# A change to a kernel

A Trainium2 kernel in Tile for eight cores. Each change is traced through the code before it is run; then its result is given, and at the end why.

## The inputs

From the reference program:

~~~python
kernel_name = 'mk_seq_preln_d2_jaxref_r8_4b84d8'
~~~

The reference program's inputs, by name, type and shape, before any split over the cores:

~~~text
L0_attn_in_features: bfloat16 [16, 256, 128]
L0_attn_Wq: bfloat16 [128, 128]
L0_attn_Wk: bfloat16 [128, 128]
L0_attn_Wv: bfloat16 [128, 128]
L0_attn_Wo: bfloat16 [128, 128]
L0_ffn_router_w: bfloat16 [128, 8]
L0_ffn_router_b: bfloat16 [8]
L0_ffn_w1: bfloat16 [8, 128, 512]
L0_ffn_b1: bfloat16 [8, 512]
L0_ffn_w2: bfloat16 [8, 512, 128]
L0_ffn_b2: bfloat16 [8, 128]
L1_attn_wq: bfloat16 [64, 128]
L1_attn_wk: bfloat16 [64, 128]
L1_attn_wv: bfloat16 [64, 128]
L1_attn_wo: bfloat16 [128, 64]
L1_ffn_w_gate: bfloat16 [128, 8]
L1_ffn_b_gate: bfloat16 [8]
L1_ffn_W1: bfloat16 [8, 128, 512]
L1_ffn_b1: bfloat16 [8, 512]
L1_ffn_W2: bfloat16 [8, 512, 128]
L1_ffn_b2: bfloat16 [8, 128]
~~~

## The kernel

This version passes the check below.

~~~python
import contextlib
import math
from concourse import bass, mybir
from concourse.masks import make_identity
BF = mybir.dt.bfloat16
F32 = mybir.dt.float32
OP = mybir.AluOpType
AF = mybir.ActivationFunctionType
AX = mybir.AxisListType
EPS = 1e-5
STAGES = ("prep_w", "pre0", "prep_e", "prep_l1", "heads0", "route0", "ffn0", "at_pre", "at_g", "at_post", "route1", "ffn1", "send")
BIAS = {(n, i): 2000 * (3 - i) for n in STAGES for i in range(4)}
WINDOW = 0
GOOD = 0x41800000
FILLEND = 21000
PSUM_LEN = {"g": 3, "b": 3, "op": 1, "y": 1}
SB_LEN = {"ht": 8, "pt": 6}
HOP = {"PE": 200, "ACT": 180, "DVE": 170, "POOL": 200}
SAME = {"PE": 0, "ACT": 140, "DVE": 60, "POOL": 80}
WARM = 5500
SWITCH = 108
class Buf:
    def __init__(self, make, tag=None):
        self.make, self.tag, self.tile, self.users, self.turn = make, tag, None, [], None
    def __call__(self):
        if self.tile is None:
            self.tile = self.make()
        return self.tile
class Op:
    def __init__(self, eng, emit, r, w, bias, at):
        self.eng, self.emit, self.bias, self.at = eng, emit, bias, at
        self.deps, self.succ, self.bufs = set(), [], []
        self.start = self.end = self.on = None
        self.rows = 128
        self.keys = (r, w)
class Plan:
    def __init__(self):
        self.ops, self.wr, self.rd = [], {}, {}
    def op(self, eng, emit, r=(), w=(), bias=0, at=0):
        o = Op(eng, emit, r, w, bias, at)
        for k in r:
            o.deps.update(self.wr.get(k, ()))
            self.rd.setdefault(k, []).append(o)
        for k in w:
            o.deps.update(self.wr.get(k, ()))
            o.deps.update(x for x in self.rd.get(k, ()) if x is not o)
            self.wr.setdefault(k, []).append(o)
        o.deps.discard(o)
        for k in list(r) + list(w):
            b = k[0] if isinstance(k, tuple) else k
            if isinstance(b, Buf) and b not in o.bufs:
                o.bufs.append(b)
                b.users.append(o)
        for d in o.deps:
            d.succ.append(o)
        self.ops.append(o)
        return o
    def order(self, window):
        lens = {**PSUM_LEN, **SB_LEN}
        cp = {}
        for o in reversed(self.ops):
            cp[o] = min(o.eng.values()) + max((cp[q] + 100 for q in o.succ), default=0)
        prio = {o: cp[o] + o.bias for o in self.ops}
        free = {e: 0 for e in ("PE", "ACT", "DVE", "POOL")}
        turns = {t: [] for t in lens}
        left = {o: len(o.deps) for o in self.ops}
        ready = [o for o in self.ops if not left[o]]
        out = []
        rows = 128
        while ready:
            cand = []
            for o in ready:
                base = o.at
                ok = True
                for b in o.bufs:
                    if b.tag in lens and b.turn is None:
                        n = len(turns[b.tag]) - lens[b.tag]
                        if n >= 0:
                            for u in turns[b.tag][n].users:
                                if u.end is None:
                                    ok = False
                                    break
                                base = max(base, u.end + HOP[u.on])
                    if not ok:
                        break
                if not ok:
                    continue
                best = None
                for e, d in o.eng.items():
                    t = max(base, free[e])
                    for q in o.deps:
                        t = max(t, q.end + (SAME[e] if q.on == e else HOP[q.on]))
                    if e == "PE":
                        if o.rows != rows:
                            t += SWITCH
                        if t < WARM:
                            d = int(d * 1.62)
                    if best is None or t + d < best[0] + best[2]:
                        best = (t, e, d)
                cand.append((best, o))
            t0 = min(c[0][0] for c in cand)
            (t, e, d), o = max((c for c in cand if c[0][0] <= t0 + window), key=lambda c: (prio[c[1]], -c[0][0]))
            o.start, o.end, o.on = t, t + d, e
            free[e] = t + d
            if e == "PE":
                rows = o.rows
            for b in o.bufs:
                if b.tag in lens and b.turn is None:
                    b.turn = len(turns[b.tag])
                    turns[b.tag].append(b)
            ready.remove(o)
            out.append(o)
            for q in o.succ:
                left[q] -= 1
                if not left[q]:
                    ready.append(q)
        assert len(out) == len(self.ops)
        out.sort(key=lambda o: o.start)
        return out
def input_shard_spec():
    return {"L0_attn_in_features": (("core_a", "core_b", "hbm"), None, None)}
def kernel(tc, ins, outs):
    nc = tc.nc
    out = outs[0]
    V, S, P, T = nc.vector, nc.scalar, nc.gpsimd, nc.tensor
    with (
        tc.tile_pool(name="const", bufs=1) as cp,
        tc.tile_pool(name="work", bufs=2) as wp,
        tc.tile_pool(name="hp", bufs=8) as hp,
        tc.tile_pool(name="slow", bufs=1) as sp,
        tc.psum_pool(name="psum", bufs=1) as pp,
        tc.manual_schedule(),
    ):
        plan = Plan()
        cur = [0]
        stage = [""]
        uid = [0]
        def ps(tag, shape, dt=F32):
            uid[0] += 1
            n = f"{tag}{uid[0]}"
            return Buf(lambda: pp.tile(shape, dt, name=n, tag=tag, bufs=PSUM_LEN[tag]), tag)
        def sb(shape, dt, name, tag=None):
            uid[0] += 1
            n = f"{name}_{uid[0]}"
            if tag:
                return Buf(lambda: hp.tile(shape, dt, name=n, tag=tag, bufs=SB_LEN[tag]), tag)
            return Buf(lambda: wp.tile(shape, dt, name=n, tag=n, bufs=1))
        def op(eng, emit, r=(), w=(), at=0):
            o = plan.op(eng, emit, r, w, BIAS.get((stage[0], cur[0]), 0), at)
            o.key = (stage[0], cur[0])
            return o
        def pe(ns, emit, r, w, at=0):
            return op({"PE": ns}, lambda e: emit(), r, w, at)
        def dve(ns, emit, r, w, at=0):
            return op({"DVE": ns}, lambda e: emit(), r, w, at)
        def act(ns, emit, r, w, at=0):
            return op({"ACT": ns}, lambda e: emit(), r, w, at)
        def pool(ns, emit, r, w, at=0):
            return op({"POOL": ns}, lambda e: emit(), r, w, at)
        def cp2(a_ns, d_ns, dst, src, r, w):
            def emit(e):
                if e == "ACT":
                    S.copy(out=dst(), in_=src())
                else:
                    V.tensor_copy(out=dst(), in_=src())
            return op({"ACT": a_ns, "DVE": d_ns}, emit, r, w)
        stuff = cp.tile([128, 128], BF, name="stuff")
        V.memset(stuff[:], 0.37)
        S.preload_act_table_set("natural_log_exp_and_others")
        xin = cp.tile([128, 2, 2, 128], BF, name="xin")
        xsrc = ins["L0_attn_in_features"][:, :, :].rearrange("s (b p) d -> p s b d", b=2)
        wqkvo = cp.tile([128, 4, 128], BF, name="wqkvo")
        def ldw(i):
            nc.sync.dma_start(out=wqkvo[:, i, :], in_=ins["L0_attn_" + ("Wq", "Wk", "Wv", "Wo")[i]][:, :])
        nc.sync.dma_start(out=xin[:, 0], in_=xsrc[:, 0])
        ldw(0)
        ldw(1)
        ldw(2)
        nc.sync.dma_start(out=xin[:, 1], in_=xsrc[:, 1])
        ldw(3)
        ident = cp.tile([128, 128], BF, name="ident")
        make_identity(nc, ident[:])
        cmask = cp.tile([128, 128], BF, name="cmask")
        P.memset(cmask[:], 3.0e38)
        P.affine_select(out=cmask[:], in_=cmask[:], compare_op=OP.is_ge, fill=0.0, base=0, pattern=[[1, 128]], channel_multiplier=-1)
        gm = cp.tile([128, 4], F32, name="gm")
        V.tensor_reduce(out=gm[:], in_=ident[:].rearrange("p (g j d) -> p j g d", g=4, j=4), axis=AX.XY, op=OP.add)
        idm = cp.tile([128, 4, 128], BF, name="idm")
        for j in range(4):
            S.activation(out=idm[:, j, :], in_=ident[:], func=AF.Copy, scale=gm[:, j:j + 1])
        idg = cp.tile([128, 4, 128], BF, name="idg")
        P.memset(idg[:], 0.0)
        for g in range(4):
            P.tensor_copy(out=idg[:, g, 32 * g:32 * g + 32], in_=ident[:, 32 * g:32 * g + 32])
        epst = cp.tile([128, 1], F32, name="epst")
        P.memset(epst[:], EPS)
        names = [
            dict(rw="L0_ffn_router_w", rb="L0_ffn_router_b", w1="L0_ffn_w1", b1="L0_ffn_b1", w2="L0_ffn_w2", b2="L0_ffn_b2"),
            dict(rw="L1_ffn_w_gate", rb="L1_ffn_b_gate", w1="L1_ffn_W1", b1="L1_ffn_b1", w2="L1_ffn_W2", b2="L1_ffn_b2"),
        ]
        W1, W0b, W1p, W2, B2, RW = [], [], [], [], [], []
        lw = cp.tile([128, 3, 128], BF, name="lw")
        P.memset(lw[64:128], 0.0)
        lwo = cp.tile([128, 128], BF, name="lwo")
        P.memset(lwo[:, 64:128], 0.0)
        for l in range(2):
            n = names[l]
            rw = cp.tile([128, 8], BF, name=f"rw{l}")
            rw0 = cp.tile([128, 8], BF, name=f"rw0_{l}")
            b2 = cp.tile([128, 128], BF, name=f"b2_{l}")
            P.memset(b2[:], 0.0)
            w1 = cp.tile([128, 8, 512], BF, name=f"w1_{l}")
            w0b = cp.tile([128, 8, 512], BF, name=f"w0b_{l}")
            w1p = cp.tile([128, 8, 512], BF, name=f"w1p_{l}")
            w2 = cp.tile([128, 8, 4, 128], BF, name=f"w2_{l}")
            P.memset(w0b[0:1].rearrange("p e h -> p (e h)").bitcast(F32), 0.0)
            P.memset(rw0[0:1], 0.0)
            for hh in range(2):
                es = slice(hh * 4, hh * 4 + 4)
                nc.sync.dma_start(out=w0b[1:128, es, :], in_=ins[n["w1"]][es, 0, :].unsqueeze(0).to_broadcast([127, 4, 512]))
                if hh == 0:
                    nc.sync.dma_start(out=rw[1:128], in_=ins[n["rw"]][1:128, :])
                    nc.sync.dma_start(out=rw0[1:128], in_=ins[n["rw"]][0:1, :].to_broadcast([127, 8]))
                    nc.sync.dma_start(out=rw[0:1], in_=ins[n["rb"]][:].unsqueeze(0))
                nc.sync.dma_start(out=w1[1:128, es, :], in_=ins[n["w1"]][es, 1:128, :].rearrange("e d h -> d e h"))
                nc.sync.dma_start(out=w1[0:1, es, :], in_=ins[n["b1"]][es, :].unsqueeze(0))
            nc.sync.dma_start(out=b2[0:8, :], in_=ins[n["b2"]][:, :])
            for hh in range(2):
                es = slice(hh * 4, hh * 4 + 4)
                nc.sync.dma_start(out=w2[:, es, :, :], in_=ins[n["w2"]][es, :, :].rearrange("e (p c) d -> p e c d", c=4))
            if l == 0:
                for i, nn in enumerate(("wq", "wk", "wv")):
                    nc.sync.dma_start(out=lw[0:64, i, :], in_=ins["L1_attn_" + nn][:, :])
                nc.sync.dma_start(out=lwo[:, 0:64], in_=ins["L1_attn_wo"][:, :])
            W1.append(w1); W0b.append(w0b); W1p.append(w1p); W2.append(w2); B2.append(b2); RW.append((rw, rw0))
        ones = cp.tile([128, 128], BF, name="ones")
        P.memset(ones[:], 1.0)
        base = cp.tile([128, 1], F32, name="base")
        P.memset(base[:], float(math.exp(1.0 / 8.0 ** 0.5)))
        neg1 = cp.tile([128, 1], F32, name="neg1")
        P.memset(neg1[:], -1.0)
        def slow(kTs, qm, vas, oT):
            n = cur[0]
            nb = len(kTs)
            qd = nc.dram_tensor(f"qd{n}", [128, 128], BF)
            kd = nc.dram_tensor(f"kd{n}", [128, nb, 128], BF)
            qs = sp.tile([128, 128], BF, name="qs", tag="qs")
            P.tensor_tensor(out=qs[:], in0=qm[:, 0, :], in1=qm[:, 1, :], op=OP.add)
            P.tensor_tensor(out=qs[:], in0=qs[:], in1=qm[:, 2, :], op=OP.add)
            P.tensor_tensor(out=qs[:], in0=qs[:], in1=qm[:, 3, :], op=OP.add)
            P.dma_start(out=qd[:, :], in_=qs[:])
            kt = sp.tile([128, 2, 128], BF, name="kt", tag="kt")
            for kb in range(nb):
                ks = sp.tile([128, 128], BF, name="ks", tag="ks")
                P.tensor_tensor(out=ks[:], in0=kTs[kb][:, 0, :], in1=kTs[kb][:, 1, :], op=OP.add)
                P.tensor_tensor(out=ks[:], in0=ks[:], in1=kTs[kb][:, 2, :], op=OP.add)
                P.tensor_tensor(out=ks[:], in0=ks[:], in1=kTs[kb][:, 3, :], op=OP.add)
                P.dma_start(out=kd[:, kb, :], in_=ks[:])
                for c in range(0, 128, 32):
                    P.dma_start(out=kt[:, kb, c:c + 32], in_=kd[c:c + 32, kb, :].rearrange("c k -> k c"))
            for hg in range(2):
                qb = sp.tile([128, 64, 128], BF, name="qb", tag="qb")
                P.dma_start(out=qb[:], in_=qd[hg * 64:hg * 64 + 64, :].unsqueeze(0).to_broadcast([128, 64, 128]))
                sc = sp.tile([128, 2, 8, 128], F32, name="sc", tag="ssc")
                tmp = sp.tile([128, 8, 128], F32, name="tmp", tag="tmp")
                m2 = sp.tile([2, 8, 128], F32, name="m2", tag="m2")
                big = qb[:].rearrange("p a q -> p (a q)").bitcast(F32).rearrange("p (i h q) -> p i h q", i=4, h=8)
                mx = big[0:1, 0:2]
                tm2 = big[:, 2]
                for kb in range(nb):
                    for d in range(8):
                        kv = kt[:, kb, hg * 64 + d:hg * 64 + 64:8].unsqueeze(2).to_broadcast([128, 8, 128])
                        P.tensor_tensor(out=(sc[:, kb] if d == 0 else tmp[:]), in0=qb[:, d::8, :], in1=kv, op=OP.mult)
                        if d:
                            P.tensor_tensor(out=sc[:, kb], in0=sc[:, kb], in1=tmp[:], op=OP.add)
                    if kb == nb - 1:
                        P.affine_select(out=sc[:, kb], in_=sc[:, kb], compare_op=OP.is_ge, fill=-1e30, base=0, pattern=[[0, 8], [1, 128]], channel_multiplier=-1)
                    P.tensor_reduce(out=(m2, tmp)[kb][0:1], in_=sc[:, kb], axis=AX.C, op=OP.max)
                if nb == 2:
                    P.dma_start(out=m2[1:2], in_=tmp[0:1])
                P.tensor_reduce(out=mx[:, 0], in_=m2[0:nb], axis=AX.C, op=OP.max)
                P.partition_broadcast(tmp[:].rearrange("p h q -> p (h q)"), mx[:, 0].rearrange("p h q -> p (h q)"))
                for kb in range(nb):
                    P.tensor_tensor(out=sc[:, kb], in0=sc[:, kb], in1=tmp[:], op=OP.subtract)
                    P.tensor_tensor(out=sc[:, kb].rearrange("p h q -> p (h q)"), in0=base[:].to_broadcast([128, 1024]), in1=sc[:, kb].rearrange("p h q -> p (h q)"), op=OP.pow)
                orow = sp.tile([1, 8, 128], BF, name="orow", tag="orow")
                for d in (8, 0, 1, 2, 3, 4, 5, 6, 7):
                    for kb in range(nb):
                        vv = vas[kb][:, hg * 8:hg * 8 + 8, d].unsqueeze(2).to_broadcast([128, 8, 128])
                        P.tensor_tensor(out=(tmp[:], tm2)[kb], in0=sc[:, kb], in1=vv, op=OP.mult)
                    if nb == 2:
                        P.tensor_tensor(out=tmp[:], in0=tmp[:], in1=tm2, op=OP.add)
                    P.tensor_reduce(out=mx[:, 0 if d == 8 else 1], in_=tmp[:], axis=AX.C, op=OP.add)
                    if d == 8:
                        P.tensor_tensor(out=mx[:, 0], in0=mx[:, 0], in1=neg1[0:1, :].unsqueeze(2).to_broadcast([1, 8, 128]), op=OP.pow)
                    else:
                        P.tensor_tensor(out=orow[:], in0=mx[:, 1], in1=mx[:, 0], op=OP.mult)
                        P.dma_start(out=oT[hg * 64 + d:hg * 64 + 64:8, :], in_=orow[:])
        wT = cp.tile([128, 2, 128], BF, name="wT")
        wkT = cp.tile([128, 4, 128], BF, name="wkT")
        wqT = cp.tile([128, 4, 128], BF, name="wqT")
        lwoT = cp.tile([128, 128], BF, name="lwoT")
        AB = cp.tile([128, 2, 128], BF, name="AB")
        RWp = [cp.tile([128, 2, 8], BF, name=f"rhl{l}") for l in range(2)]
        scale = float(1.0 / 8.0 ** 0.5)
        def flat(ap):
            return ap.rearrange("p a b -> p (a b)")
        def prep_w():
            for i, (dst, msk) in enumerate(((wqT, idm), (wkT, idg))):
                qp = ps("b", [128, 512])
                pe(265, lambda qp=qp, i=i, msk=msk: T.matmul(qp()[:], lhsT=wqkvo[:, i, :], rhs=flat(msk[:]), start=True, stop=True), [], [qp], 3050 + 300 * i)
                cp2(478, 598, lambda dst=dst: flat(dst[:]), lambda qp=qp: qp()[:], [qp], ["wqT" if i == 0 else "wkT"])
            for i in range(2):
                to = ps("b", [128, 128], BF)
                pe(66, lambda i=i, to=to: T.transpose(out=to()[:], in_=wqkvo[:, 2 + i, :], identity=ident[:]), [], [to], 4200 + 1500 * i)
                cp2(158, 131, lambda i=i: wT[:, i], lambda to=to: to()[:], [to], ["wT%d" % i])
        def prep_l1():
            tp = ps("g", [128, 128], BF)
            pe(66, lambda: T.transpose(out=tp()[:], in_=lwo[:], identity=ident[:]), [], [tp], 22000)
            cp2(158, 131, lambda: lwoT[:], lambda: tp()[:], [tp], ["lwoT"])
            ab = ps("g", [128, 2, 128])
            pe(66, lambda: T.matmul(ab()[:, 0, :], lhsT=lw[:, 0, :], rhs=lw[:, 1, :], start=True, stop=True), [], [(ab, 0)], 22000)
            cp2(158, 198, lambda: AB[:, 0, :], lambda: ab()[:, 0, :], [(ab, 0)], ["AB0"])
            pe(66, lambda: T.matmul(ab()[:, 1, :], lhsT=lw[:, 2, :], rhs=lwoT[:], start=True, stop=True), ["lwoT"], [(ab, 1)], 22000)
            dve(198, lambda: V.tensor_scalar(out=AB[:, 1, :], in0=ab()[:, 1, :], scalar1=float((3.0 / 64.0) ** 0.5), scalar2=None, op0=OP.mult), [(ab, 1)], ["AB1"])
        def prep_e(l):
            for e in range(8):
                for u in range(2):
                    def sub(eng, e=e, u=slice(256 * u, 256 * u + 256)):
                        (V if eng == "DVE" else P).tensor_tensor(out=W1p[l][:, e, u], in0=W1[l][:, e, u], in1=W0b[l][:, e, u], op=OP.subtract)
                    op({"POOL": 580, "DVE": 200} if l == 0 else {"POOL": 580}, sub, [], [("w1p", l, e)], (7000, 18800)[l] + 3200 * (e // 4))
            rw, rw0 = RW[l]
            rf = cp.tile([128, 8], F32, name=f"rf{l}")
            hl = RWp[l]
            t = (9000, 19000)[l]
            k = ("rf", l)
            pool(155, lambda: P.tensor_tensor(out=rf[:], in0=rw[:], in1=rw0[:], op=OP.subtract), [], [k], t)
            pool(130, lambda: P.tensor_copy(out=hl[:, 0, :], in_=rf[:]), [k], [("rw0", l)])
            pool(155, lambda: P.tensor_tensor(out=hl[:, 1, :], in0=rf[:], in1=hl[:, 0, :], op=OP.subtract), [k, ("rw0", l)], [("rw", l)])
        def ln(x, xk, ones_col, at=0):
            st, mv, rs, xh = sb([128, 6], F32, "st"), sb([128, 2], F32, "mv"), sb([128, 2], F32, "rs"), sb([128, 128], BF, "xh")
            lo = 1 if ones_col else 0
            if ones_col:
                pool(30, lambda: P.memset(xh()[:, 0:1], 1.0), [], [(xh, "one")])
            dve(202, lambda: V.bn_stats(out=st()[:], in_=x()), xk, [st], at)
            dve(75, lambda: V.bn_aggr(out=mv()[:], in_=st()[:]), [st], [mv])
            act(188, lambda: S.activation(out=rs()[:, 0:1], in_=mv()[:, 1:2], func=AF.Ln, bias=epst[:, 0:1]), [mv], [(rs, 0)])
            act(95, lambda: S.activation(out=rs()[:, 1:2], in_=rs()[:, 0:1], func=AF.Exp, scale=-0.5), [(rs, 0)], [(rs, 1)])
            dve(240, lambda: V.tensor_scalar(out=xh()[:, lo:], in0=x()[:, lo:], scalar1=mv()[:, 0:1], scalar2=rs()[:, 1:2], op0=OP.subtract, op1=OP.mult), [mv, (rs, 1)], [xh])
            return xh
        def tr(xh, extra=()):
            t = ps("g", [128, 128], BF)
            pe(66, lambda: T.transpose(out=t()[:], in_=xh()[:], identity=ident[:]), [xh, *extra], [t])
            xT = sb([128, 128], BF, "xT")
            cp2(158, 131, lambda: xT()[:], lambda: t()[:], [t], [xT])
            return xT
        def pre0(s, b):
            x0 = xin[:, s, b, :]
            xh = ln(lambda: x0, [], False, 2650 + 1400 * s)
            xT = tr(xh)
            kq = []
            for wn, wm in (("wkT", wkT), ("wqT", wqT)):
                qp = ps("g", [128, 512])
                def qmm(qp=qp, wm=wm):
                    for j in range(4):
                        T.matmul(qp()[:, 128 * j:128 * j + 128], lhsT=wm[:, j, :], rhs=xT()[:], start=True, stop=True)
                pe(264, qmm, [xT, wn], [qp])
                qm = sb([128, 4, 128], BF, "qm")
                cp2(478, 598, lambda qm=qm: flat(qm()[:]), lambda qp=qp: qp()[:], [qp], [qm])
                kq.append(qm)
            kT, qm = kq
            vp = ps("g", [128, 128])
            pe(66, lambda: T.matmul(vp()[:], lhsT=xT()[:], rhs=wT[:, 0, :], start=True, stop=True), [xT, "wT0"], [vp])
            va = sb([128, 16, 9], BF, "va")
            pool(71, lambda: P.memset(va()[:, :, 8:9], 1.0), [], [(va, "one")])
            cp2(190, 198, lambda: va()[:, :, 0:8], lambda: vp()[:].rearrange("p (h d) -> p h d", d=8), [vp], [va])
            return x0, kT, qm, va
        def heads0(b, x0, kTs, qm, vas):
            opb = ps("op", [128, 512])
            def ov():
                return opb()[:, 0:144].rearrange("p (h d) -> p h d", h=16)
            vk = list(vas) + [(v, "one") for v in vas]
            for g in range(4):
                for jj in range(1 + b):
                    sc = ps("b", [128, 512])
                    pt = sb([128, 4, 128], BF, "pt", "pt")
                    if b == 0:
                        pe(262, lambda sc=sc, g=g: T.matmul(sc()[:], lhsT=kTs[0]()[:, g, :], rhs=flat(qm()[:]), start=True, stop=True), [kTs[0], qm], [sc])
                    else:
                        def scm(sc=sc, g=g, jj=jj):
                            for kb in range(2):
                                T.matmul(sc()[:, 256 * kb:256 * kb + 256], lhsT=kTs[kb]()[:, g, :], rhs=flat(qm()[:, 2 * jj:2 * jj + 2, :]), start=True, stop=True)
                        pe(270, scm, [*kTs, qm], [sc])
                    act(478, lambda sc=sc, pt=pt: S.activation(out=flat(pt()[:]), in_=sc()[:], func=AF.Exp, scale=scale), [sc], [pt])
                    n = 4 if b == 0 else 2
                    def mask(eng, pt=pt, n=n):
                        dg = pt()[:, 4 - n:4, :]
                        if eng == "POOL":
                            P.affine_select(out=dg, in_=dg, compare_op=OP.is_ge, fill=0.0, base=0, pattern=[[0, n], [1, 128]], channel_multiplier=-1)
                        else:
                            V.tensor_tensor(out=dg, in0=dg, in1=cmask[:].unsqueeze(1).to_broadcast([128, n, 128]), op=OP.min)
                    op({"DVE": 335, "POOL": 650} if n == 4 else {"DVE": 202, "POOL": 351}, mask, [], [pt])
                    def av(pt=pt, g=g, jj=jj):
                        if b == 0:
                            for j in range(4):
                                T.matmul(ov()[:, 4 * g + j, :], lhsT=pt()[:, j, :], rhs=vas[0]()[:, 4 * g + j, :], start=True, stop=True)
                            return
                        for ji in range(2):
                            h = 4 * g + 2 * jj + ji
                            for kb in range(2):
                                T.matmul(ov()[:, h, :], lhsT=pt()[:, 2 * kb + ji, :], rhs=vas[kb]()[:, h, :], start=(kb == 0), stop=(kb == 1))
                    pe(130, av, [pt, *vk], [(opb, g, jj)])
            ok = [(opb, g, jj) for g in range(4) for jj in range(1 + b)]
            rc, w, fl, fs = sb([128, 16], F32, "rc"), sb([128, 16], BF, "w"), sb([1, 16], F32, "fl"), sb([1, 1], F32, "fs")
            dve(165, lambda: V.reciprocal(out=rc()[:], in_=ov()[:, :, 8]), ok, [rc])
            dve(85, lambda: V.tensor_tensor(out=w()[:], in0=ov()[:, :, 8], in1=rc()[:], op=OP.add), [rc], [w])
            pe(30, lambda: T.matmul(opb()[:, 200:216], lhsT=ones[:], rhs=w()[:], start=True, stop=True), [w], [(opb, "f")])
            dve(81, lambda: V.tensor_scalar(out=fl()[:], in0=opb()[0:1, 200:216], scalar1=1e20, scalar2=0.0, op0=OP.is_lt, op1=OP.add, accum_out=fs()[:]), [(opb, "f")], [fs])
            o = sb([128, 128], BF, "o")
            dve(202, lambda: V.tensor_tensor(out=o()[:].rearrange("p (h d) -> p h d", d=8), in0=ov()[:, :, 0:8], in1=rc()[:].unsqueeze(2).to_broadcast([128, 16, 8]), op=OP.mult), [rc, *ok], [o])
            oT = tr(o)
            bits = []
            k = cur[0]
            def load():
                bits.append(P.value_load(fs()[0:1, 0:1].bitcast(mybir.dt.int32)))
            def branch():
                cur[0] = k
                with tc.If(bits[0] != GOOD):
                    slow([t() for t in kTs], qm(), [t() for t in vas], oT())
            pool(300, load, [fs], ["bits%d" % k])
            pool(350, branch, ["bits%d" % k, *kTs, qm, *vk], [oT])
            wo = ps("g", [128, 128])
            pe(66, lambda: T.matmul(wo()[:], lhsT=oT()[:], rhs=wT[:, 1, :], start=True, stop=True), [oT, "wT1"], [wo])
            x1 = sb([128, 128], F32, "x1")
            dve(202, lambda: V.tensor_tensor(out=x1()[:], in0=wo()[:], in1=x0, op=OP.add), [wo], [x1])
            return x1
        def route(l, x):
            xh = ln(x, [x], True)
            xT = tr(xh, [(xh, "one")])
            lg = ps("g", [128, 8])
            def lmm():
                for i in range(2):
                    T.matmul(lg()[:], lhsT=xT()[:], rhs=RWp[l][:, i, :], start=(i == 0), stop=(i == 1))
            pe(60, lmm, [xT, ("rw0", l), ("rw", l)], [lg])
            nm, E, sm, gb, m8 = (sb([128, n], dt, nn) for n, dt, nn in ((1, F32, "nm"), (8, F32, "E"), (1, F32, "sm"), (128, BF, "gb"), (8, F32, "m8")))
            pool(70, lambda: P.memset(gb()[:, 8:], 0.0), [], [(gb, "pad")])
            dve(75, lambda: V.max(out=m8()[:], in_=lg()[:]), [lg], [m8])
            if l == 0:
                dve(70, lambda: V.tensor_scalar(out=nm()[:], in0=m8()[:, 0:1], scalar1=-1.0, scalar2=None, op0=OP.mult), [m8], [nm])
                act(151, lambda: S.activation(out=E()[:], in_=lg()[:], func=AF.Exp, bias=nm()[:]), [lg, nm], [E])
                dve(138, lambda: V.scalar_tensor_tensor(out=gb()[:, 0:8], in0=lg()[:], scalar=m8()[:, 1:2], in1=E()[:], op0=OP.is_ge, op1=OP.mult), [lg, m8, E], [gb])
                dve(77, lambda: V.tensor_reduce(out=sm()[:], in_=gb()[:, 0:8], axis=AX.X, op=OP.add), [gb], [sm])
            else:
                dve(133, lambda: V.tensor_scalar(out=gb()[:, 0:8], in0=lg()[:], scalar1=m8()[:, 0:1], scalar2=None, op0=OP.is_ge), [lg, m8], [gb])
                dve(70, lambda: V.tensor_scalar(out=nm()[:], in0=m8()[:, 0:1], scalar1=-1.0, scalar2=None, op0=OP.mult), [m8], [nm])
                act(240, lambda: S.activation(out=E()[:], in_=lg()[:], func=AF.Exp, bias=nm()[:], accum_out=sm()[:]), [lg, nm], [sm])
            rs = sb([128, 1], F32, "rsm")
            dve(75, lambda: V.reciprocal(out=rs()[:], in_=sm()[:]), [sm], [rs])
            xg = sb([128, 8, 128], BF, "xg")
            for ep in range(2):
                gp = ps("g", [128, 4, 128])
                def gmm(gp=gp, ep=ep):
                    for ei in range(4):
                        T.matmul(gp()[:, ei, :], lhsT=gb()[:, 4 * ep + ei:4 * ep + ei + 1].to_broadcast([128, 128]), rhs=ident[:], start=True, stop=True)
                pe(264, gmm, [gb], [gp])
                for lo, hi in (((0, 1), (1, 4)) if ep == 0 else ((0, 4),)):
                    n = hi - lo
                    dve(69 + 133 * n, lambda gp=gp, lo=lo, hi=hi, ep=ep: V.tensor_tensor(out=xg()[:, 4 * ep + lo:4 * ep + hi], in0=gp()[:, lo:hi], in1=xT()[:].unsqueeze(1).to_broadcast([128, hi - lo, 128]), op=OP.mult), [gp, xT], [(xg, 4 * ep + q) for q in range(lo, hi)])
            gt = ps("g", [128, 128], BF)
            pe(66, lambda: T.transpose(out=gt()[:], in_=gb()[:], identity=ident[:]), [gb, (gb, "pad")], [gt])
            gT = sb([128, 128], BF, "gT")
            cp2(158, 131, lambda: gT()[:], lambda: gt()[:], [gt], [gT])
            return x, xg, gT, rs
        def ffn(l, x, xg, gT, rs, obf=None):
            yp = ps("y", [128, 128])
            for e in range(8):
                hb = ps("b", [128, 512])
                def hmm(hb=hb, e=e):
                    for c in range(4):
                        T.matmul(hb()[:, c * 128:(c + 1) * 128], lhsT=W1p[l][:, e, c::4], rhs=xg()[:, e, :], start=True, stop=True)
                pe(264, hmm, [(xg, e), ("w1p", l, e)], [hb])
                ht = sb([128, 4, 128], BF, "ht", "ht")
                def relu(eng, hb=hb, ht=ht):
                    if eng == "ACT":
                        S.activation(out=flat(ht()[:]), in_=hb()[:], func=AF.Relu)
                    else:
                        V.tensor_scalar(out=flat(ht()[:]), in0=hb()[:], scalar1=0.0, scalar2=None, op0=OP.max)
                op({"ACT": 478, "DVE": 598}, relu, [hb], [ht])
                def ymm(ht=ht, e=e):
                    for c in range(4):
                        T.matmul(yp()[:], lhsT=ht()[:, c, :], rhs=W2[l][:, e, c, :], start=(e == 0 and c == 0), stop=(e == 7 and c == 3))
                if e == 4:
                    pe(66, lambda: T.matmul(yp()[:], lhsT=gT()[:], rhs=B2[l][:], start=False, stop=False), [gT], [yp])
                pe(264, ymm, [ht], [yp], (13500, 23500)[l])
            xo = sb([128, 128], F32, "xo") if obf is None else Buf(lambda: obf)
            dve(263, lambda: V.scalar_tensor_tensor(out=xo()[:], in0=yp()[:], scalar=rs()[:], in1=x()[:], op0=OP.mult, op1=OP.add), [yp, rs, x], [xo])
            return xo
        def at_pre(x):
            xh = ln(x, [x], False)
            xT = tr(xh)
            up = ps("g", [128, 128])
            pe(66, lambda: T.matmul(up()[:], lhsT=AB[:, 0, :], rhs=xT()[:], start=True, stop=True), [xT, "AB0"], [up])
            uT = sb([128, 128], BF, "uT")
            cp2(158, 198, lambda: uT()[:], lambda: up()[:], [up], [uT])
            return xh, uT
        def at_g(xhs):
            gp = ps("g", [128, 128])
            def gmm():
                for b in range(2):
                    T.matmul(gp()[:], lhsT=xhs[b]()[:], rhs=xhs[b]()[:], start=(b == 0), stop=(b == 1))
            pe(132, gmm, xhs, [gp])
            G = sb([128, 128], BF, "G")
            cp2(158, 198, lambda: G()[:], lambda: gp()[:], [gp], [G])
            tp = ps("g", [128, 128])
            pe(66, lambda: T.matmul(tp()[:], lhsT=G()[:], rhs=AB[:, 1, :], start=True, stop=True), [G, "AB1"], [tp])
            t1 = sb([128, 128], BF, "t1")
            cp2(158, 198, lambda: t1()[:], lambda: tp()[:], [tp], [t1])
            return t1
        def at_post(x, uT, t1):
            ap_ = ps("g", [128, 128])
            pe(66, lambda: T.matmul(ap_()[:], lhsT=uT()[:], rhs=t1()[:], start=True, stop=True), [uT, t1], [ap_])
            x3 = sb([128, 128], F32, "x3")
            dve(202, lambda: V.tensor_tensor(out=x3()[:], in0=ap_()[:], in1=x()[:], op=OP.add), [ap_, x], [x3])
            return x3
        mine = cp.tile([128, 4, 128], BF, name="mine")
        every = [cp.tile([128, 8, 128], BF, name=f"every{i}") for i in range(4)]
        oview = out[:, :, :].rearrange("(r s) (b p) d -> s b p r d", s=2, b=2)
        def on(k, f, *a_, **kw):
            cur[0] = k
            stage[0] = f.__name__ + (str(a_[0]) if f.__name__ in ("route", "ffn") else "")
            return f(*a_, **kw)
        on(0, prep_w)
        p = [on(i, pre0, *divmod(i, 2)) for i in range(4)]
        on(0, prep_e, 0)
        on(1, prep_e, 1)
        on(0, prep_l1)
        x1, r0, x2, x3, r1 = [], [], [], [], []
        for i in range(4):
            s_, b_ = divmod(i, 2)
            x1.append(on(i, heads0, b_, p[i][0], [p[2 * s_ + k][1] for k in range(b_ + 1)], p[i][2], [p[2 * s_ + k][3] for k in range(b_ + 1)]))
            r0.append(on(i, route, 0, x1[i]))
        for i in range(4):
            x2.append(on(i, ffn, 0, *r0[i]))
        for s_ in range(2):
            pr = [on(2 * s_ + b_, at_pre, x2[2 * s_ + b_]) for b_ in range(2)]
            t1 = on(2 * s_, at_g, [q[0] for q in pr])
            for b_ in range(2):
                x3.append(on(2 * s_ + b_, at_post, x2[2 * s_ + b_], pr[b_][1], t1))
        for i in range(4):
            r1.append(on(i, route, 1, x3[i]))
        box = []
        for i in range(4):
            y = on(i, ffn, 1, *r1[i], obf=mine[:, i, :])
            def send(i=i):
                cc = box[0]
                cc.remote_dma_broadcast_einops(every[i][:], mine[:, i, :], remote_sem=cc.sems[i], repeat="R p f -> S p R f")
                cc.wait_inc(cc.sems[i], 16, acquire=[every[i][:]])
                (nc.sync, nc.scalar)[i % 2].dma_start(out=oview[i // 2, i % 2], in_=every[i][:])
            stage[0] = "send"
            o_ = op({'POOL': 500}, lambda e, send=send: send(), [y], [])
            o_.send = True
        seq = plan.order(WINDOW)
        junk = pp.tile([128, 512], F32, name="junk", tag="y", bufs=1)
        busy = sorted((o_.start - (SWITCH if o_.rows == 32 else 0), o_.end) for o_ in seq if o_.on == "PE")
        fill, t_ = [], 500
        for a_, z_ in busy:
            while t_ < FILLEND:
                d_ = 107 if t_ < WARM else 56
                if t_ + d_ > a_:
                    break
                fill.append(t_)
                t_ += d_
            t_ = max(t_, z_)
        with contextlib.ExitStack() as es:
            for o_ in seq:
                while fill and fill[0] <= o_.start:
                    fill.pop(0)
                    T.matmul(junk[:, 0:128], lhsT=stuff[:], rhs=stuff[:], start=True, stop=True)
                if getattr(o_, "send", False) and not box:
                    box.append(es.enter_context(tc.collective(replica_groups=[list(range(8))], shared_outs=[e[:] for e in every], sems=4)))
                o_.emit(o_.on)
~~~

## The check

Each version is built for the chip and then run in the instruction-level simulator with its race detector on. The run must end, and the outputs must be finite and agree with the reference within bounds. A version can fail by a data race, a semaphore race, a deadlock, NaN or inf, wrong values, a read of memory that it has not written, or a refusal by the build. The simulator fills memory that was never written with NaN and refuses most reads of bytes that still belong to an earlier tile. Tile gives a tile its slot at its first write; tiles of one tag take their slots in the order in which the code first writes them, while other ready work may be reordered; a deadlock over slots is found when the kernel is built.

## Change 1, to the kernel above

~~~diff
--- before.py
+++ after.py
@@ -240,50 +240,57 @@
         neg1 = cp.tile([128, 1], F32, name="neg1")
         P.memset(neg1[:], -1.0)
         def slow(kTs, qm, vas, oT):
-            n = cur[0]
             nb = len(kTs)
-            qd = nc.dram_tensor(f"qd{n}", [128, 128], BF)
-            kd = nc.dram_tensor(f"kd{n}", [128, nb, 128], BF)
-            qs = sp.tile([128, 128], BF, name="qs", tag="qs")
-            P.tensor_tensor(out=qs[:], in0=qm[:, 0, :], in1=qm[:, 1, :], op=OP.add)
-            P.tensor_tensor(out=qs[:], in0=qs[:], in1=qm[:, 2, :], op=OP.add)
-            P.tensor_tensor(out=qs[:], in0=qs[:], in1=qm[:, 3, :], op=OP.add)
-            P.dma_start(out=qd[:, :], in_=qs[:])
-            kt = sp.tile([128, 2, 128], BF, name="kt", tag="kt")
-            for kb in range(nb):
-                ks = sp.tile([128, 128], BF, name="ks", tag="ks")
-                P.tensor_tensor(out=ks[:], in0=kTs[kb][:, 0, :], in1=kTs[kb][:, 1, :], op=OP.add)
-                P.tensor_tensor(out=ks[:], in0=ks[:], in1=kTs[kb][:, 2, :], op=OP.add)
-                P.tensor_tensor(out=ks[:], in0=ks[:], in1=kTs[kb][:, 3, :], op=OP.add)
-                P.dma_start(out=kd[:, kb, :], in_=ks[:])
-                for c in range(0, 128, 32):
-                    P.dma_start(out=kt[:, kb, c:c + 32], in_=kd[c:c + 32, kb, :].rearrange("c k -> k c"))
+            def unmask(src, name):
+                t = sp.tile([128, 128], BF, name=name, tag=name)
+                P.tensor_tensor(out=t[:], in0=src[:, 0, :], in1=src[:, 1, :], op=OP.add)
+                P.tensor_tensor(out=t[:], in0=t[:], in1=src[:, 2, :], op=OP.add)
+                P.tensor_tensor(out=t[:], in0=t[:], in1=src[:, 3, :], op=OP.add)
+                return t
+            qs = unmask(qm, "qs")
+            ks = [unmask(kTs[kb], f"ks{kb}") for kb in range(nb)]
+            acc = sp.tile([128, 128], F32, name="sacc", tag="sacc")
+            P.memset(acc[:], 0.0)
             for hg in range(2):
+                sel = ident[:, hg * 64:hg * 64 + 64]
+                big = sp.tile([128, 64, 128], BF, name="big", tag="big")
+                row = sp.tile([1, 64 * 128], BF, name="row", tag="row")
                 qb = sp.tile([128, 64, 128], BF, name="qb", tag="qb")
-                P.dma_start(out=qb[:], in_=qd[hg * 64:hg * 64 + 64, :].unsqueeze(0).to_broadcast([128, 64, 128]))
-                sc = sp.tile([128, 2, 8, 128], F32, name="sc", tag="ssc")
+                kt = sp.tile([128, 2, 64], BF, name="kt", tag="kt")
+                for src, dst in [(qs, qb)] + [(ks[kb], big) for kb in range(nb)]:
+                    P.tensor_tensor(out=big[:], in0=src[:].unsqueeze(1).to_broadcast([128, 64, 128]), in1=sel.unsqueeze(2).to_broadcast([128, 64, 128]), op=OP.mult)
+                    P.tensor_reduce(out=row[:], in_=flat(big[:]), axis=AX.C, op=OP.add)
+                    P.partition_broadcast(flat(dst[:]), row[:])
+                    if dst is big:
+                        P.tensor_tensor(out=big[:], in0=big[:], in1=ident[:].unsqueeze(1).to_broadcast([128, 64, 128]), op=OP.mult)
+                        w = 64
+                        while w:
+                            P.tensor_tensor(out=big[:, :, 0:w], in0=big[:, :, 0:w], in1=big[:, :, w:2 * w], op=OP.add)
+                            w //= 2
+                        P.tensor_copy(out=kt[:, ks.index(src), :], in_=big[:, :, 0])
+                sc = sp.tile([128, 2, 8, 128], F32, name="ssc", tag="ssc")
                 tmp = sp.tile([128, 8, 128], F32, name="tmp", tag="tmp")
-                m2 = sp.tile([2, 8, 128], F32, name="m2", tag="m2")
-                big = qb[:].rearrange("p a q -> p (a q)").bitcast(F32).rearrange("p (i h q) -> p i h q", i=4, h=8)
-                mx = big[0:1, 0:2]
-                tm2 = big[:, 2]
+                f32 = flat(qb[:]).bitcast(F32).rearrange("p (i h q) -> p i h q", i=4, h=8)
+                mx = f32[0:1, 0:2]
+                tm2 = f32[:, 2]
                 for kb in range(nb):
                     for d in range(8):
-                        kv = kt[:, kb, hg * 64 + d:hg * 64 + 64:8].unsqueeze(2).to_broadcast([128, 8, 128])
+                        kv = kt[:, kb, d::8].unsqueeze(2).to_broadcast([128, 8, 128])
                         P.tensor_tensor(out=(sc[:, kb] if d == 0 else tmp[:]), in0=qb[:, d::8, :], in1=kv, op=OP.mult)
                         if d:
                             P.tensor_tensor(out=sc[:, kb], in0=sc[:, kb], in1=tmp[:], op=OP.add)
                     if kb == nb - 1:
                         P.affine_select(out=sc[:, kb], in_=sc[:, kb], compare_op=OP.is_ge, fill=-1e30, base=0, pattern=[[0, 8], [1, 128]], channel_multiplier=-1)
-                    P.tensor_reduce(out=(m2, tmp)[kb][0:1], in_=sc[:, kb], axis=AX.C, op=OP.max)
-                if nb == 2:
-                    P.dma_start(out=m2[1:2], in_=tmp[0:1])
-                P.tensor_reduce(out=mx[:, 0], in_=m2[0:nb], axis=AX.C, op=OP.max)
-                P.partition_broadcast(tmp[:].rearrange("p h q -> p (h q)"), mx[:, 0].rearrange("p h q -> p (h q)"))
+                for kb in range(nb):
+                    P.tensor_reduce(out=mx[:, kb], in_=sc[:, kb], axis=AX.C, op=OP.max)
+                    P.partition_broadcast(flat(tmp[:]), flat(mx[:, kb]))
+                    if kb == 1:
+                        P.tensor_copy(out=tmp[0:1], in_=mx[:, 0])
+                        P.tensor_reduce(out=mx[:, 1], in_=tmp[:], axis=AX.C, op=OP.max)
+                        P.partition_broadcast(flat(tmp[:]), flat(mx[:, 1]))
                 for kb in range(nb):
                     P.tensor_tensor(out=sc[:, kb], in0=sc[:, kb], in1=tmp[:], op=OP.subtract)
-                    P.tensor_tensor(out=sc[:, kb].rearrange("p h q -> p (h q)"), in0=base[:].to_broadcast([128, 1024]), in1=sc[:, kb].rearrange("p h q -> p (h q)"), op=OP.pow)
-                orow = sp.tile([1, 8, 128], BF, name="orow", tag="orow")
+                    P.tensor_tensor(out=flat(sc[:, kb]), in0=base[:].to_broadcast([128, 1024]), in1=flat(sc[:, kb]), op=OP.pow)
                 for d in (8, 0, 1, 2, 3, 4, 5, 6, 7):
                     for kb in range(nb):
                         vv = vas[kb][:, hg * 8:hg * 8 + 8, d].unsqueeze(2).to_broadcast([128, 8, 128])
@@ -293,9 +300,16 @@
                     P.tensor_reduce(out=mx[:, 0 if d == 8 else 1], in_=tmp[:], axis=AX.C, op=OP.add)
                     if d == 8:
                         P.tensor_tensor(out=mx[:, 0], in0=mx[:, 0], in1=neg1[0:1, :].unsqueeze(2).to_broadcast([1, 8, 128]), op=OP.pow)
-                    else:
-                        P.tensor_tensor(out=orow[:], in0=mx[:, 1], in1=mx[:, 0], op=OP.mult)
-                        P.dma_start(out=oT[hg * 64 + d:hg * 64 + 64:8, :], in_=orow[:])
+                        continue
+                    P.tensor_tensor(out=mx[:, 1], in0=mx[:, 1], in1=mx[:, 0], op=OP.mult)
+                    P.partition_broadcast(flat(tmp[:]), flat(mx[:, 1]))
+                    P.tensor_tensor(out=tmp[:], in0=tmp[:], in1=sel[:, d::8].unsqueeze(2).to_broadcast([128, 8, 128]), op=OP.mult)
+                    for w in (4, 2, 1):
+                        P.tensor_tensor(out=tmp[:, 0:w], in0=tmp[:, 0:w], in1=tmp[:, w:2 * w], op=OP.add)
+                    P.tensor_tensor(out=acc[:], in0=acc[:], in1=tmp[:, 0], op=OP.add)
+            P.tensor_copy(out=oT[:], in_=acc[:])
+        def flat(ap):
+            return ap.rearrange("p a b -> p (a b)")
         wT = cp.tile([128, 2, 128], BF, name="wT")
         wkT = cp.tile([128, 4, 128], BF, name="wkT")
         wqT = cp.tile([128, 4, 128], BF, name="wqT")
~~~

### Trace

1. The hunks, in order.
- The head of `slow`: `n`, `qd` and `kd` go. The DMAs to DRAM and back go. `unmask` builds `qs`, `ks0` and `ks1`, and `sacc` (F32 [128,128]) is cleared.
- Per `hg`: new tiles `big` [128,64,128] BF, `row` [1,8192] BF and `kt` [128,2,64] BF, beside `qb`. Selection by `ident`, a reduce over axis C and a broadcast replace the broadcast DMA. A halving loop over `w` fills `kt`.
- Score and maximum: `m2` goes. `mx` and `tm2` are still views of `qb`, now through `f32`. The maximum of two key blocks goes through `tmp[0:1]`.
- Output: `orow` and its DMA go. The row is broadcast, masked by `sel`, folded with `w` = 4, 2, 1, and added to `acc`. One copy writes `oT`.
- `flat` is also defined right after `slow`.

2. Names. `slow` calls `flat`, a closure name of `kernel`. `slow` runs from `branch`, at emission, long after both `def flat` lines. The second definition is identical. `ident` is written by `make_identity` at the top. `ks.index(src)` finds `ks[0]` by identity. For `ks[1]` it first compares two distinct tiles, and their comparison is not printed. No failure follows from the printed lines.

3. Is the row selection right? `big[p,a,q] = src[p,q] * ident[p, 64hg+a]`. Summing over p leaves `src[64hg+a, q]`. For hg=0, a=0 that is row 0; for hg=0, a=37 it is row 37; for hg=1, a=63 it is row 127. One term is non-zero, so the sum is exact even when rounded to bf16. `row` holds 64*128 = 8192 elements, which matches `flat(big[:])`. The selection closes on values.

4. Is `kt` the transpose? After the broadcast `big[p,a,k] = K[64hg+a,k]`. Times `ident[p,k]` this leaves only k=p. The fold goes w=64 (0:64 plus 64:128), then 32, 16, 8, 4, 2, 1 (0:1 plus 1:2), and `1//2` = 0 stops it. Column 0 is `K[64hg+a,p]`, which goes to `kt[p,kb,a]`. `kt[:, kb, d::8]` has 8 entries, a = d, d+8, ..., d+56, as `qb[:, d::8, :]` has. With nb=1 only `kt[:,0]` is written and read. This closes.

5. Can `mx`, inside `qb`, destroy queries that are still needed? `f32` splits 16384 bytes into four parts of 4096. Both kb trips of the score loop finish reading `qb` before the separate maximum loop writes `mx`. `tm2` is part 2, while `mx` is parts 0 and 1 of partition 0. No overlap.

6. Maximum for nb=2. Trip kb=0: `mx[:,0]` is the maximum of block 0, broadcast into `tmp`. Trip kb=1: `mx[:,1]` is the maximum of block 1, broadcast; then `tmp[0:1]` takes `mx[:,0]`. The reduce over 128 partitions sees block 0's maximum once and block 1's 127 times. The result is the joint maximum. For nb=1 trip 0 suffices. This closes.

7. Output. For d=8 `mx[:,0]` becomes the reciprocal and `continue` skips the rest. For d=0, `mx[:,1]` is the normalised row for eight heads. Broadcast and multiplied by `sel[:, d::8]`, partition p keeps head h only where p = 64hg+8h+d. The folds 4, 2, 1 sum the eight heads. Over hg and d each partition gets exactly one contribution. `acc` was cleared, so `oT` is complete. d=7, hg=1, h=7 gives p = 127.

8. Ordering. The Trainium skill's GPSIMD page warns that consecutive Pool instructions do not order the eight cores. `row`, `mx` and `tmp` cross partitions repeatedly. All are tiles, and Tile tracks dependencies through tile accesses and supplies the semaphores, inside the If too. The removed DMAs leave no wait behind. All operands are in SBUF, so the Pool engine's ban on PSUM is met.

9. Are the new operands acceptable to the builder? The new `P.tensor_reduce(out=row[:], in_=flat(big[:]), axis=AX.C, op=OP.add)` accumulates into `row`, declared BF. Every other add-reduce writes F32: `gm`, `sm`, and `mx`, which is a `bitcast(F32)` view. `fl`'s `accum_out=fs()` is F32 as well. The removed version had no bf16 add-reduce, and its bf16 adds were elementwise `tensor_tensor`. The builder checks low-precision accumulation, and no line here grants an exemption. That the sum is exact (step 3) comes from the data, which a check on dtypes cannot see. This suspicion stays open and points to a refusal.

10. Space, since 16 KiB tiles were added. Slow pool before: 256+512+256+16384+8192+4096+4096+2048 = 35840 bytes per partition. After: qs, ks0, ks1 768; sacc 512; big, row, qb 49152; kt 256; ssc 8192; tmp 4096; total 62976. `row` has one partition but still takes 16384 bytes on all.

11. Const pool, small tiles padded to 32 bytes. Up to `lwo`: stuff 256, xin 1024, wqkvo 1024, ident 256, cmask 256, gm 32, idm 1024, idg 1024, epst 32, lw 768, lwo 256 = 5952. Per layer: four of 8192, b2 256, rw and rw0 64 = 33088, twice 66176. ones, base, neg1 320. wT, wkT, wqT, lwoT, AB 3328. rhl and rf 128. mine 1024, every 8192. Total 85120.

12. Work pool, each tile with its own tag. 16 ln × 352 = 5632. 20 xT × 256 = 5120. qm 8 × 1024 = 8192. va 4 × 288 = 1152. heads0 4 × 960 = 3840. route 8 × 2720 = 21760. xo 2048, uT 1024, G and t1 1024, x3 2048. Total 51840. Pool `hp`: 8×1024 + 6×1024 = 14336.

13. Sum: 85120 + 51840 + 14336 + 62976 = 214272. The Trainium skill's SBUF page gives 224 KiB less 16 KiB of descriptor scratch, about 208 KiB = 212992. The total is more than 1,200 bytes over. Before the change it was 187136, which fits. Without padding to 32 bytes the small tiles would give back about 1844 bytes and it would just fit, so the margin depends on the padding and the exact limit.

14. Weighing. The arithmetic of the new path is right, and its ordering is left to tracked tiles. Two faults remain, both met at build: the padded total more than 1,200 bytes above the usable SBUF, and the bf16 destination of an add-reduce over partitions. Either one refuses the kernel before any simulation. The bf16 accumulation holds whatever the exact limit is, and the space total is close but over. The forecast is a refusal by the build.

Verdict before the run: the build refuses it (chance of passing: 17 in 100).

### Result

The version was refused by the build.

~~~text
ValueError: Not accumulating in float32! This might be a precision bug. Fix or silence `with nc.allow_low_precision(reason=...):`
~~~

## Trying a fix

Step 9 found this fault: `Not accumulating in float32!` belongs to the add-reduce over `AX.C` into the BF tile `row`. A repair needs an F32 destination; chunks of 8 rows provide it and also shrink the 16384-byte `row` behind steps 10 and 13.

~~~diff
--- before.py
+++ after.py
@@ -255,11 +255,14 @@
                 sel = ident[:, hg * 64:hg * 64 + 64]
                 big = sp.tile([128, 64, 128], BF, name="big", tag="big")
-                row = sp.tile([1, 64 * 128], BF, name="row", tag="row")
+                row = sp.tile([1, 8, 128], F32, name="row", tag="row")
+                tmp = sp.tile([128, 8, 128], F32, name="tmp", tag="tmp")
                 qb = sp.tile([128, 64, 128], BF, name="qb", tag="qb")
                 kt = sp.tile([128, 2, 64], BF, name="kt", tag="kt")
                 for src, dst in [(qs, qb)] + [(ks[kb], big) for kb in range(nb)]:
-                    P.tensor_tensor(out=big[:], in0=src[:].unsqueeze(1).to_broadcast([128, 64, 128]), in1=sel.unsqueeze(2).to_broadcast([128, 64, 128]), op=OP.mult)
-                    P.tensor_reduce(out=row[:], in_=flat(big[:]), axis=AX.C, op=OP.add)
-                    P.partition_broadcast(flat(dst[:]), row[:])
+                    for c in range(0, 64, 8):
+                        P.tensor_tensor(out=tmp[:], in0=src[:].unsqueeze(1).to_broadcast([128, 8, 128]), in1=sel[:, c:c + 8].unsqueeze(2).to_broadcast([128, 8, 128]), op=OP.mult)
+                        P.tensor_reduce(out=row[:], in_=tmp[:], axis=AX.C, op=OP.add)
+                        P.partition_broadcast(flat(tmp[:]), flat(row[:]))
+                        P.tensor_copy(out=dst[:, c:c + 8, :], in_=tmp[:])
                     if dst is big:
                         P.tensor_tensor(out=big[:], in0=big[:], in1=ident[:].unsqueeze(1).to_broadcast([128, 64, 128]), op=OP.mult)
@@ -270,5 +273,4 @@
                         P.tensor_copy(out=kt[:, ks.index(src), :], in_=big[:, :, 0])
                 sc = sp.tile([128, 2, 8, 128], F32, name="ssc", tag="ssc")
-                tmp = sp.tile([128, 8, 128], F32, name="tmp", tag="tmp")
                 f32 = flat(qb[:]).bitcast(F32).rearrange("p (i h q) -> p i h q", i=4, h=8)
                 mx = f32[0:1, 0:2]
~~~

Every add-reduce over axis C now writes F32, in the form the kernel already used for `mx`. Each sum has one non-zero term, so the copy to BF is exact. `row` falls from 16384 to 4096 bytes, which lowers the padded total from 214272 to 201984, below 212992. New risks are the longer Pool sequence inside the If and the comparison in `ks.index`, which the first refusal may have hidden. Both look small. Chance of passing: 82 in 100.

The patched version passed the check.

The run confirms that an F32 `row` is accepted and that the version builds and passes; it was not run on a chip. The patch cures the fault. An F32 destination was not the only way past the refusal: the message also offers `with nc.allow_low_precision(reason=...):`. The patch gives up the single pass: each source now takes eight trips of four Pool instructions instead of three instructions. The smaller `row` went in together with the new dtype, so the space shortfall was never tested alone. The result does not show whether the arm with `slow` was taken.

## Why change 1 failed

The rule comes from the message: an add-reduction must accumulate in float32 unless it stands under `nc.allow_low_precision(reason=...)`. It goes by the dtype of the destination, so a sum with one non-zero term gets no exemption. Before the change no such reduction stood here: the rows were selected by a broadcast DMA, and the BF adds were elementwise `tensor_tensor`. `slow` is traced when `branch` is emitted, so the refusal comes while the kernel is built, whether or not a run would take the If.

On a chip. The build refuses this version, so no program exists and nothing reaches a chip.

The trace in hindsight. Step 9 decided it, and it holds: it inferred a check on dtypes without a printed rule, and the message bears it out. The sums in steps 10 to 13 recount to 62976, 85120, 51840, 14336 and 214272, which is more than 1,200 above about 208 KiB. Step 14's second fault, space, was not tested, because the message stops the build on precision and the patched version needs only 201984. Step 2's doubt over `ks.index(src)` is settled for the build: the patched version keeps that line and builds.

To carry over. When a copy or DMA is replaced by an add-reduction used as a selection, check the destination dtype of each new reduce: exactness of the data does not by itself exempt a bf16 output. Reduce into float32, in chunks if space is short, and copy the exact values to bf16 afterwards; or, where the sum is known to be exact, state that as the reason in `nc.allow_low_precision`.
